# A change to a kernel

A Trainium2 kernel in raw Bass. Each change is traced through the code before it is run; then its result is given, and at the end why.

## The inputs

From the reference program:

~~~python
kernel_name = 'mk_decoder_postln_d1_seqx_r8_bbb4d6'
~~~

The reference program's inputs, by name, type and shape:

~~~text
x: float32 [16, 128, 128]
ctx_1024: float32 [16, 128, 128]
L0_attn_ln_gamma: float32 [128]
L0_attn_ln_beta: float32 [128]
L0_attn_w_qkv: float32 [128, 3072]
L0_attn_w_out: float32 [1024, 128]
L0_attn_b_out: float32 [128]
L0_ffn_gate_w: float32 [128, 8]
L0_ffn_gate_b: float32 [8]
L0_ffn_w1: float32 [8, 128, 512]
L0_ffn_b1: float32 [8, 512]
L0_ffn_w2: float32 [8, 512, 128]
L0_ffn_b2: float32 [8, 128]
L0_ffn_ln_g: float32 [128]
L0_ffn_ln_b: float32 [128]
~~~

## The kernel

This version passes the check below. Parts that the changes do not touch are left out, as marked.

~~~python
import math
from contextlib import ExitStack
import concourse.bass as bass
from concourse import mybir
F32 = mybir.dt.float32
F32R = mybir.dt.float32r
U32 = mybir.dt.uint32
ALU = mybir.AluOpType
ACT = mybir.ActivationFunctionType
AX = mybir.AxisListType
B, N, D = 16, 128, 128
H, HD = 16, 64
PAIRS = H // 2
QUADS = H // 4
E, F = 8, 512
FT = F // 128
CHUNK = 512
BLOCK = 512
NBLOCKS = B * N // BLOCK
TPB = BLOCK // N
WCOLS = E * F // B
EPS = 1e-5
INV_TEMP = 1.0 / 0.9
CROSS_SCALE = float(D) ** -0.5
CHUNKS = [0, 2 * CHUNK, CHUNK, 3 * CHUNK, 4 * CHUNK, 5 * CHUNK]
ROPE_CHUNKS = 4
COS, SIN = 0, 1
def head_of(t, j):
    return 4 * (t // 2) + j, t % 2
def made(count, most):
    return min(count, most) if isinstance(count, int) else count
class Count:
    def __init__(self, register, times=1, plus=0):
        self.register, self.times, self.plus = register, times, plus
    def __add__(self, n):
        return Count(self.register, self.times, self.plus + n)
    def __sub__(self, n):
        return self + -n
    def __mul__(self, n):
        return Count(self.register, self.times * n, self.plus * n)
    __radd__, __rmul__ = __add__, __mul__
def at(n):
    if isinstance(n, int):
        return n
    value = n.register * n.times if n.times != 1 else n.register
    return value + n.plus if n.plus else value
class Turn:
    def __init__(self, i, parity):
        self.i, self.parity, self.b = i, parity, 2 * i + parity
    def has(self, k):
        return not isinstance(self.b, int) or 0 <= self.b + k < B
    def ring(self, k):
        return (self.parity + k) % 2
def turns(eng, iteration):
    for b in range(-3, 4):
        iteration(Turn(b // 2, b % 2))
    with eng.Fori(0, B // 2 - 4) as i:
        iteration(Turn(Count(i, 1, 2), 0))
        iteration(Turn(Count(i, 1, 2), 1))
    for b in range(B - 4, B + 3):
        iteration(Turn(b // 2, b % 2))
def drained(b, slot):
    return (b, slot) if isinstance(b, int) and b >= B else None
def after(eng, sem, count):
    if not isinstance(count, int) or count > 0:
        eng.wait_ge(sem, at(count))
def decoder_kernel(nc, x, ctx_kv, ln_gamma, ln_beta, w_qkv, w_out, b_out, gate_w, gate_b,
                   w1, b1, w2, b2, ffn_g, ffn_b, rope, masks, out):
    with ExitStack() as stack:
        def sb(name, shape, dt=F32):
            return stack.enter_context(nc.sbuf_tensor(name, shape, dt))
        def sem(name):
            return stack.enter_context(nc.semaphore(name))
        gates_dram = nc.dram_tensor("gates_by_expert", (E, B * N), F32, kind="Internal").ap()
        ps = stack.enter_context(nc.psum_tensor("ps", [128, 8, 512], F32))
# ... lines 76 to 84 left out
        fin_ps = ps[:, 7, :]
# ... lines 86 to 90 left out
        ropes = sb("ropes", [128, 2, 2, HD])
# ... lines 92 to 94 left out
        bout_bc = sb("bout_bc", [128, D])
        gateb_bc = sb("gateb_bc", [128, E])
        ffng_bc = sb("ffng_bc", [128, D])
        ffnb_bc = sb("ffnb_bc", [128, D])
# ... lines 99 to 105 left out
        wout = sb("wout", [128, PAIRS, D])
# ... lines 107 to 109 left out
        x_all = sb("x_all", [128, B, D])
# ... lines 111 to 144 left out
        gates_bc = rotT[:, :, :, :, :].rearrange("p r q a b -> p (r q a b)").rearrange("p (e n) -> p e n", e=E)
        weighted = [probs[:, n, :, :].rearrange("p a b -> p (a b)") for n in range(2)]
        acc = probs[:, 2, :, :].rearrange("p a b -> p (a b)")
        logits = sb("logits", [128, B, E])
        top = sb("top", [128, B, 8])
# ... lines 150 to 154 left out
        gatesT = headsT[0:E, :, :, :].rearrange("p r a b -> p (r a b)")
        z1 = v_sb[:, 0, 0:BLOCK].rearrange("p (t d) -> p t d", t=TPB)
        z2 = v_sb[:, 0, BLOCK:2 * BLOCK].rearrange("p (t d) -> p t d", t=TPB)
        res = v_sb[:, 1, 0:BLOCK].rearrange("p (t d) -> p t d", t=TPB)
        class Norm:
            def __init__(self, name, tiles=1):
                self.stats = sb(name + "_stats", [128, tiles, 6])
                self.mv = sb(name + "_mv", [128, tiles, 2])
                self.veps = sb(name + "_veps", [128, tiles])
                self.rstd = sb(name + "_rstd", [128, tiles])
                self.s_stats = sem(name + "_stats_made")
                self.s_mv = sem(name + "_moments_made")
                self.s_veps = sem(name + "_veps_made")
                self.s_rstd = sem(name + "_rstd_made")
            def moments(self, dve, tiles, n):
                k = len(tiles)
                for t, tile in enumerate(tiles):
                    dve.bn_stats(self.stats[:, t, :], tile).then_inc(self.s_stats, 1)
                dve.wait_ge(self.s_stats, at(k * n))
                dve.memset(hold[:, :], 0.0)
                for t in range(k):
                    dve.bn_aggr(self.mv[:, t, :], self.stats[:, t, :]).then_inc(self.s_mv, 1)
                dve.wait_ge(self.s_mv, at(k * n))
                dve.tensor_scalar(self.veps[:, 0:k], self.mv[:, :, 1], EPS, None,
                                  ALU.add).then_inc(self.s_veps, 1)
            def root(self, pool, n):
                pool.wait_ge(self.s_veps, at(n))
                k = self.rstd.shape[1]
                pool.tensor_tensor(self.rstd[:, :], self.veps[:, :], half[:, :].to_broadcast([128, k]),
                                   ALU.pow).then_inc(self.s_rstd, 1)
        norm_x, norm_1, norm_2 = Norm("norm_x"), Norm("norm_1"), Norm("norm_2")
        norm_f, norm_3 = Norm("norm_f", TPB), Norm("norm_3", TPB)
        s_x = [sem("x_first_loaded"), sem("x_rest_loaded")]
        s_first = sem("ident_and_vectors_loaded")
        s_rope = sem("rope_tables_loaded")
        s_const = sem("other_consts_loaded")
        s_wqkv = [sem(f"wqkv_chunk_{c}_loaded") for c in range(6)]
        s_ctx = [sem("ctx_even_loaded"), sem("ctx_odd_loaded")]
        s_w = [sem("w_even_loaded"), sem("w_odd_loaded")]
        s_turned = sem("three_transposed")
        s_x2T = sem("x2_transposed")
        s_proj = sem("proj_made")
        s_rotT = sem("rot_transposed")
        s_scores = sem("scores_made")
        s_probsT = sem("probs_transposed")
        s_pv = sem("pv_made")
        s_attn = sem("attn_out_made")
        s_dots = sem("cross_dots_made")
        s_cprobsT = sem("cross_probs_transposed")
        s_cross = sem("cross_out_made")
        s_vecT = sem("vec_transposed")
        s_vec = sem("vec_cols_made")
        s_half = sem("half_set")
        s_wqkv_lo = [sem("wqkv_even_lo_made"), sem("wqkv_odd_lo_made")]
# ... lines 209 to 235 left out
        s_xn_lo = sem("xn_lo_made")
        s_x2_kept = sem("x2_kept")
        s_x2_lo = sem("x2_lo_made")
        s_w_lo = sem("w_lo_made")
        s_logits = sem("logits_made")
        s_gsteps = sem("gating_steps_done")
        s_gexp = sem("gate_exp_made")
        s_gatesT = sem("gates_transposed")
        s_gatesT_sb = sem("gatesT_copied")
        s_gates_out = sem("gates_stored")
        s_gbc = [sem(f"gates_bc_loaded_{e}") for e in range(E)]
        s_h = sem("hidden_made")
        s_gelu = sem("gelu_made")
        s_g_lo = sem("gelu_lo_made")
        s_oe = sem("expert_out_made")
        s_b2 = sem("b2_part_made")
        s_weighted = sem("expert_weighted")
        s_acc = sem("experts_summed")
        s_fin = sem("moe_transposed")
        s_z = sem("ffn_normalised")
        s_affine = sem("ffn_affine_made")
        s_res = sem("final_normalised")
        s_out = sem("out_stored")
        block = stack.enter_context(nc.Block())
        def bcast(v):
            return v.rearrange("(a n) -> a n", a=1).to_broadcast([128, v.shape[0]])
        def store(sp, k):
            sp.wait_ge(s_res, at(k + 1))
            sp.dma_start(out[bass.ds(at(TPB * k), TPB)].rearrange("b p d -> p b d"), res).then_inc(s_out, 16)
        @block.sync
        def _(sp):
            sp.sem_inc(s_out, 16)
            x_t = x.rearrange("b p d -> p b d")
            sp.dma_start(x_all[:, 0:2, :], x_t[:, 0:2, :]).then_inc(s_x[0], 16)
            for c, col in enumerate(CHUNKS):
                sp.dma_start(wqkv_in[c], w_qkv[:, col:col + CHUNK]).then_inc(s_wqkv[c], 16)
            sp.dma_start(x_all[:, 2:B, :], x_t[:, 2:B, :]).then_inc(s_x[1], 16)
            others = [(bout_bc[:, :], bcast(b_out)), (wout[:, :, :], w_out.rearrange("(t p) d -> p t d", p=128)),
                      (cmask[:, :], masks[1]), (iota8[:, :], masks[2][:, 0:E]), (gateb_bc[:, :], bcast(gate_b)),
                      (ffng_bc[:, :], bcast(ffn_g)), (ffnb_bc[:, :], bcast(ffn_b)), (gatew[:, :], gate_w),
                      (b2_rows[:, :], b2)]
            assert 16 * len(others) == CONSTS
            for dst, src in others:
                sp.dma_start(dst, src).then_inc(s_const, 16)
            def iteration(t):
                if t.has(0):
                    r, b = t.ring(0), t.b
                    after(sp, s_w_lo, b - 1)
                    sp.dma_start(w_stage[:, r, 0, :],
                                 w1[at(t.i), :, r * WCOLS:(r + 1) * WCOLS]).then_inc(s_w[r], 16)
                    sp.dma_start(w_stage[:, r, 1, :].rearrange("p (f d) -> p f d", d=D),
                                 w2[at(t.i), r * 2 * 128:(r + 1) * 2 * 128, :].rearrange("(f p) d -> p f d", p=128)
                                 ).then_inc(s_w[r], 16)
                if t.has(-1):
                    r = t.ring(-1)
                    after(sp, s_cross, t.b - 2)
                    sp.dma_start(ctx_in[:, r, :], ctx_kv[at(t.b - 1)]).then_inc(s_ctx[r], 16)
            turns(sp, iteration)
            sp.wait_ge(s_gatesT_sb, 1)
            sp.dma_start(gates_dram[:, 0:BLOCK], gatesT[:, 0:BLOCK]).then_inc(s_gates_out, 16)
            sp.wait_ge(s_gates_out, 16)
            def gates_of(k):
                for e in range(E):
                    after(sp, s_weighted, E * (k - 1) + e + 1)
                    sp.dma_start(gates_bc[:, e, :],
                                 gates_dram[e:e + 1, bass.ds(at(BLOCK * k), BLOCK)].to_broadcast([128, BLOCK])
                                 ).then_inc(s_gbc[e], 16)
            gates_of(0)
            sp.wait_ge(s_gatesT_sb, NBLOCKS)
            sp.dma_start(gates_dram[:, BLOCK:B * N], gatesT[:, BLOCK:B * N]).then_inc(s_gates_out, 16)
            sp.wait_ge(s_gates_out, 32)
            with sp.Fori(0, NBLOCKS - 1) as k:
                gates_of(Count(k, 1, 1))
                store(sp, Count(k))
            store(sp, NBLOCKS - 1)
            sp.wait_ge(s_out, 16 * (NBLOCKS + 1))
        @block.scalar
        def _(act):
            for dst, src in [(ident[:, :], masks[0]), (vec_rows[0:1, :], ln_gamma.rearrange("(a n) -> a n", a=1)),
                             (vec_rows[1:2, :], ln_beta.rearrange("(a n) -> a n", a=1)),
                             (vec_rows[2:2 + E * FT, :], b1.rearrange("e (f p) -> (e f) p", p=128))]:
                act.dma_start(dst, src).then_inc(s_first, 16)
            act.dma_start(ropes[:, :, :, :], rope).then_inc(s_rope, 16)
            def wqkv_high(c):
                act.wait_ge(s_wqkv[c], 16)
                act.activation(wqkv_hi[:, c, :], wqkv_in[c], ACT.Copy).then_inc(s_wqkv_hi, 1)
            wqkv_high(0)
            wqkv_high(1)
            act.wait_ge(s_vec, 1)
            def gelu(k, s):
                act.wait_ge(s_h, at(E * FT * k + s + 1))
                after(act, s_g_lo, E * FT * k + s - 1)
                after(act, s_oe, E * FT * k + s - 3)
                b1_col = vec_cols[:, 2 + s:3 + s]
                act.activation(g_f[s % 2], h_ps[s % 4], ACT.Gelu, bias=b1_col).then_inc(s_gelu, 1)
                act.activation(g_hi[:, s % 4, :], h_ps[s % 4], ACT.Gelu, bias=b1_col).then_inc(s_gelu, 1)
            early = {(B + 1, 2): 0, (B + 1, 3): 1, (B + 2, 0): 2, (B + 2, 1): 3, (B + 2, 3): 4}
            def drain(b, slot):
                if drained(b, slot) in early:
                    gelu(0, early[b, slot])
            def exps(b, t):
                act.wait_ge(s_negmax, at(4 * b + t + 1))
                after(act, s_probsT, 4 * (b - 1) + t + 1)
                for h in range(4):
                    e = act.activation(probs[:, t, h, :], score_ps[t % 2][:, h * N:(h + 1) * N], ACT.Exp,
                                       bias=negmax[:, t, h:h + 1], accum_out=den[:, t, h:h + 1])
                e.then_inc(s_exp, 1)
            def probsT_copy(b, t):
                act.wait_ge(s_probsT, at(4 * b + t + 1))
                after(act, s_pv, 2 * b + t // 2)
                act.activation(probsT[:, t % 2, :, :].rearrange("p a b -> p (a b)"), probsT_ps,
                               ACT.Copy).then_inc(s_probsT_sb, 1)
            def rotT_copy(b, r, c):
                act.wait_ge(s_rotT, at(4 * b + c + 1))
                act.activation(rotT[:, r, c % 2, 4 * (c // 2):4 * (c // 2) + 4, :],
                               turn_ps.rearrange("p (a b) -> p a b", a=4), ACT.Copy).then_inc(s_rotT_sb, 1)
            def iteration(t):
# ... lines 353 to 368 left out
                drain(b, 0)
                if isinstance(b, int) and b == -2:
                    for c in range(2, 6):
                        wqkv_high(c)
# ... lines 373 to 421 left out
        def _(pool):
            pool.wait_ge(s_half, 1)
            def wqkv_low(c):
                pool.wait_ge(s_wqkv_hi, c + 1)
                pool.tensor_tensor(wqkv_lo[:, c, :], wqkv_in[c], wqkv_hi[:, c, :],
                                   ALU.subtract).then_inc(s_wqkv_lo[1], 1)
            def gate_exp(part):
                pool.wait_ge(s_gsteps, GATE_STEPS * part + GATE_DIFF)
                n0, n1 = ROUTED[part]
                pool.tensor_tensor(pair_g[:, 1, n0:n1], euler[:, :].to_broadcast([128, n1 - n0]), pair_g[:, 0, n0:n1],
                                   ALU.pow).then_inc(s_gexp, 1)
            def rotate(b, c):
                pool.wait_ge(s_roped, at(4 * b + c + 1))
                after(pool, s_rotT, 4 * b + c - 1)
                o = rot[:, c % 2, :].rearrange("p (h s j) -> p h s j", s=2, j=HD // 2)
                co = rope_cos[:, c % 2, :].rearrange("p (h s j) -> p h s j", s=2, j=HD // 2)
                si = rope_sin[:, c % 2, :].rearrange("p (h s j) -> p h s j", s=2, j=HD // 2)
                pool.tensor_tensor(o[:, :, 0, :], co[:, :, 0, :], si[:, :, 1, :], ALU.add)
                pool.tensor_tensor(o[:, :, 1, :], co[:, :, 1, :], si[:, :, 0, :], ALU.add).then_inc(s_rot, 1)
            def normalise(b, t):
                pool.wait_ge(s_rden, at(4 * b + t + 1))
                pool.tensor_tensor(probs[:, t, :, :], probs[:, t, :, :],
                                   rden[:, t, :].unsqueeze(2).to_broadcast([128, 4, N]),
                                   ALU.mult).then_inc(s_probs, 1)
            def iteration(t):
                b = t.b
                if t.has(-1):
                    normalise(b - 1, 3)
                if t.has(-3):
                    norm_2.root(pool, b - 2)
                if t.has(1):
                    rotate(b + 1, 0)
# ... lines 454 to 457 left out
                if t.has(2):
                    pool.wait_ge(s_xn, at(2 * (b + 3)))
                    pool.tensor_tensor(xn_lo[:, t.ring(2), :], xn_f[:, t.ring(2), :], xn_hi[:, t.ring(2), :],
                                       ALU.subtract).then_inc(s_xn_lo, 1)
                if t.has(-3):
                    pool.wait_ge(s_x2, at(b - 2))
                    pool.tensor_copy(x_all[:, bass.ds(at(b - 3), 1), :], x2[:, t.ring(-3), :].unsqueeze(1)).then_inc(s_x2_kept, 1)
                if t.has(0):
                    normalise(b, 1)
                if t.has(3):
                    norm_x.root(pool, b + 4)
                if isinstance(b, int) and b == -3:
                    wqkv_low(1)
                if isinstance(b, int) and b == -2:
                    wqkv_low(3)
                    wqkv_low(5)
                if t.has(1):
                    rotate(b + 1, 2)
                if t.has(-1):
                    norm_1.root(pool, b)
                if t.has(0):
                    normalise(b, 2)
                if t.has(-3):
                    pool.wait_ge(s_x2T_sb, at(2 * (b - 2)))
                    pool.tensor_tensor(x2T_lo[:, bass.ds(at((b - 3) * N), N)], x2T[:, bass.ds(at((b - 3) * N), N)],
                                       x2T_hi[:, bass.ds(at((b - 3) * N), N)], ALU.subtract).then_inc(s_x2_lo, 1)
                if t.has(1):
                    rotate(b + 1, 3)
                if t.has(3):
                    if isinstance(b, int) and b == -3:
                        pool.wait_ge(s_const, CONSTS)
                    pool.wait_ge(s_xc, at(b + 4))
                    pool.tensor_tensor(x_all[:, bass.ds(at(b + 3), 1), :], x_all[:, bass.ds(at(b + 3), 1), :],
                                       bout_bc[:, :].unsqueeze(1), ALU.add).then_inc(s_biased, 1)
                if t.has(0):
                    pool.wait_ge(s_w_hi, at(b + 1))
                    pool.tensor_tensor(w_lo[:, :, bass.ds(at(b * WCOLS), WCOLS)], w_stage[:, t.ring(0), :, :],
                                       w_hi[:, :, bass.ds(at(b * WCOLS), WCOLS)], ALU.subtract).then_inc(s_w_lo, 1)
                if drained(b, 3) == (B, 3):
                    gate_exp(0)
            turns(pool, iteration)
            gate_exp(1)
            def sum_expert(k, e):
                pool.wait_ge(s_weighted, at(E * k + e + 1))
                pool.wait_ge(s_acc, at(E * k + e))
                pool.tensor_tensor(acc, acc, weighted[e % 2], ALU.add).then_inc(s_acc, 1)
            def finish(k):
                norm_f.root(pool, k + 1)
                pool.wait_ge(s_z, at(4 * k + 4))
                pool.tensor_tensor(z2, z1, ffng_bc[:, :].unsqueeze(1).to_broadcast([128, TPB, D]),
                                   ALU.mult).then_inc(s_affine, 1)
                pool.wait_ge(s_affine, at(3 * k + 1))
                pool.tensor_tensor(z2, z2, ffnb_bc[:, :].unsqueeze(1).to_broadcast([128, TPB, D]),
                                   ALU.add).then_inc(s_affine, 1)
                pool.wait_ge(s_affine, at(3 * k + 2))
                pool.tensor_tensor(z2, z2, x_all[:, bass.ds(at(TPB * k), TPB), :], ALU.add).then_inc(s_affine, 1)
                norm_3.root(pool, k + 1)
            def block_of(k, first):
                for e in range(1, E):
                    if e == 2 and not first:
                        finish(k - 1)
                    sum_expert(k, e)
            block_of(0, True)
            with pool.Fori(0, NBLOCKS - 1) as k:
                block_of(Count(k, 1, 1), False)
            finish(NBLOCKS - 1)
        @block.vector
        def _(dve):
            dve.memset(euler[:, :], math.e)
            dve.memset(half[:, :], -0.5).then_inc(s_half, 1)
            def rope_products(b, c):
                dve.wait_ge(s_proj, at(6 * b + c + 1))
                after(dve, s_rot, 4 * b + c - 1)
                p = proj_ps[c % 2].rearrange("p (h j) -> p h j", j=HD)
                for kind, dst in ((COS, rope_cos), (SIN, rope_sin)):
                    table = ropes[:, c % 2, kind, :].unsqueeze(1).to_broadcast([128, CHUNK // HD, HD])
                    ins = dve.tensor_tensor(dst[:, c % 2, :].rearrange("p (h j) -> p h j", j=HD), p, table, ALU.mult)
                ins.then_inc(s_roped, 1)
            def row_max(b, t):
                dve.wait_ge(s_scores, at(4 * b + t + 1))
                dve.tensor_reduce(negmax[:, t, :], score_ps[t % 2].rearrange("p (h k) -> p h k", h=4), AX.X,
                                  ALU.max, negate=True).then_inc(s_negmax, 1)
            def recip(b, t):
                dve.wait_ge(s_exp, at(4 * b + t + 1))
                dve.reciprocal(rden[:, t, :], den[:, t, :]).then_inc(s_rden, 1)
            def heads_copy(b, r, o):
                dve.wait_ge(s_pv, at(2 * b + o + 1))
                dve.tensor_copy(headsT[:, r, 4 * o:4 * o + 4, :].rearrange("p a b -> p (a b)"),
                                pv_ps).then_inc(s_heads, 1)
            def normed(norm, n, dst, src):
                dve.wait_ge(norm.s_rstd, at(n))
                return dve.tensor_scalar(dst, src, norm.mv[:, 0, 0:1], norm.rstd[:, 0:1], ALU.subtract, ALU.mult)
            def gate_step(n, ins):
                ins.then_inc(s_gsteps, 1)
                dve.wait_ge(s_gsteps, n)
            def two_largest(part):
                n, (n0, n1) = GATE_STEPS * part, ROUTED[part]
                dve.wait_ge(s_logits, part + 1)
                lg = logits[:, n0:n1, :]
                gate_step(n + 1, dve.tensor_tensor(lg, logits_ps[part][:, n0 * E:n1 * E].rearrange("p (t e) -> p t e", e=E),
                                                   gateb_bc[:, :].unsqueeze(1).to_broadcast([128, n1 - n0, E]), ALU.add))
                gate_step(n + 2, dve.tensor_scalar(lg, lg, INV_TEMP, None, ALU.mult))
                for t in range(n0, n1):
                    ins = dve.max(top[:, t, :], logits[:, t, :])
                gate_step(n + 3, ins)
            def largest_experts(part):
                n, (n0, n1) = GATE_STEPS * part, ROUTED[part]
                gate_step(n + 4, dve.tensor_tensor(pair_g[:, 0, n0:n1], top[:, n0:n1, 1], top[:, n0:n1, 0], ALU.subtract))
                for t in range(n0, n1):
                    ins = dve.max_index(top_at[:, t, :], top[:, t, :], logits[:, t, :])
                gate_step(n + 5, ins)
                gate_step(n + 6, dve.tensor_copy(top_atf[:, n0:n1, :], top_at[:, n0:n1, 0:2]))
            def gate_pair(part):
                n, (n0, n1) = GATE_STEPS * part, ROUTED[part]
                dve.wait_ge(s_gexp, part + 1)
                d, e, g0, g1 = (pair_g[:, j, n0:n1] for j in range(4))
                gate_step(n + 7, dve.tensor_scalar(d, e, 1.0, None, ALU.add))
                gate_step(n + 8, dve.reciprocal(g0, d))
                gate_step(n + 9, dve.tensor_tensor(g1, e, g0, ALU.mult))
            def gates_of(part):
                n, (n0, n1) = GATE_STEPS * part, ROUTED[part]
                full = [128, n1 - n0, E]
                for j in range(2):
                    ins = dve.tensor_tensor(hot[:, j, n0:n1, :], iota8[:, :].unsqueeze(1).to_broadcast(full),
                                            top_atf[:, n0:n1, j:j + 1].to_broadcast(full), ALU.is_equal)
                gate_step(n + 10, ins)
                for j in range(2):
                    ins = dve.tensor_tensor(hot[:, j, n0:n1, :], hot[:, j, n0:n1, :],
                                            pair_g[:, 2 + j, n0:n1].unsqueeze(2).to_broadcast(full), ALU.mult)
                gate_step(n + 11, ins)
                gate_step(n + 12, dve.tensor_tensor(gates[:, n0:n1, :], hot[:, 0, n0:n1, :], hot[:, 1, n0:n1, :], ALU.add))
            def gates_copy(k):
                dve.wait_ge(s_gatesT, at(k + 1))
                dve.tensor_copy(gatesT[:, k * BLOCK:(k + 1) * BLOCK], gatesT_ps[k][0:E, :]).then_inc(s_gatesT_sb, 1)
            def gelu_low(k, s):
                dve.wait_ge(s_gelu, at(2 * (E * FT * k + s) + 2))
                after(dve, s_oe, E * FT * k + s - 3)
                dve.tensor_tensor(g_lo[:, s % 4, :], g_f[s % 2], g_hi[:, s % 4, :],
                                  ALU.subtract).then_inc(s_g_lo, 1)
            early = {(B + 1, 3): 0, (B + 2, 0): 1, (B + 2, 1): 2, (B + 2, 2): 3, (B + 2, 3): 4}
            def drain(b, slot):
# ... lines 599 to 612 left out
            def wqkv_low(c):
                dve.wait_ge(s_wqkv_hi, c + 1)
                dve.tensor_tensor(wqkv_lo[:, c, :], wqkv_in[c], wqkv_hi[:, c, :],
                                  ALU.subtract).then_inc(s_wqkv_lo[0], 1)
            def iteration(t):
                b = t.b
# ... lines 619 to 622 left out
                if t.has(-3):
                    dve.wait_ge(s_cross, at(b - 2))
                    dve.wait_ge(s_crden, at(b - 2))
                    dve.scalar_tensor_tensor(y2[:, :], small_ps, cden[:, 1:2], x1[:, t.ring(-3), :], ALU.mult,
                                             ALU.add).then_inc(s_y2, 1)
                    dve.wait_ge(s_y2, at(b - 2))
                    norm_2.moments(dve, [y2[:, :]], b - 2)
# ... lines 630 to 642 left out
                if t.has(-2):
                    dve.wait_ge(s_dots, at(b - 1))
                    dve.tensor_tensor(cdots[:, :], small_ps, cmask[:, :], ALU.add).then_inc(s_cdots, 1)
                    dve.wait_ge(s_cdots, at(b - 1))
                    dve.tensor_reduce(cneg[:, 0:1], cdots[:, :], AX.X, ALU.max, negate=True).then_inc(s_cmax, 1)
                    dve.wait_ge(s_cmax, at(b - 1))
                    dve.tensor_scalar(cneg[:, 1:2], cneg[:, 0:1], CROSS_SCALE, None, ALU.mult).then_inc(s_cneg, 1)
                drain(b, 1)
                if t.has(0):
# ... lines 652 to 656 left out
                if t.has(3):
                    if isinstance(b, int):
                        dve.wait_ge(s_x[0 if b + 3 < 2 else 1], 16)
                    norm_x.moments(dve, [x_all[:, bass.ds(at(b + 3), 1), :].rearrange("p a d -> p (a d)")], b + 4)
                if t.has(0):
                    recip(b, 2)
                if t.has(1):
                    rope_products(b + 1, 3)
                if t.has(-1):
                    dve.wait_ge(s_attn, at(b))
                    dve.wait_ge(s_biased, at(b))
                    dve.tensor_tensor(y1[:, :], small_ps, x_all[:, bass.ds(at(b - 1), 1), :].rearrange("p a d -> p (a d)"),
                                      ALU.add).then_inc(s_y1, 1)
                    dve.wait_ge(s_y1, at(b))
                    norm_1.moments(dve, [y1[:, :]], b)
# ... lines 672 to 674 left out
                if t.has(3):
                    after(dve, s_turned, b + 2)
                    normed(norm_x, b + 4, xc[:, t.ring(3), :],
                           x_all[:, bass.ds(at(b + 3), 1), :].rearrange("p a d -> p (a d)")).then_inc(s_xc, 1)
                if t.has(-1):
                    normed(norm_1, b, x1[:, t.ring(-1), :], y1[:, :]).then_inc(s_x1, 1)
                if t.has(-2):
                    dve.wait_ge(s_cexp, at(b - 1))
                    dve.reciprocal(cden[:, 1:2], cden[:, 0:1]).then_inc(s_crden, 1)
                if t.has(0):
                    recip(b, 3)
                drain(b, 3)
                if isinstance(b, int) and b == -3:
                    dve.wait_ge(s_vecT, 1)
                    dve.tensor_copy(vec_cols[:, :], probsT_ps[:, 0:2 + E * FT]).then_inc(s_vec, 1)
                    wqkv_low(0)
                if isinstance(b, int) and b == -2:
                    wqkv_low(2)
                    wqkv_low(4)
                    dve.wait_ge(s_rope, 16)
                    dve.wait_ge(s_const, CONSTS)
            turns(dve, iteration)
            def weigh(k, e):
                dve.wait_ge(s_oe, at(E * FT * k + FT * (e + 1)))
                dve.wait_ge(s_gbc[e], at(16 * (k + 1)))
                after(dve, s_acc, E * k + e - 1)
                dve.tensor_tensor(weighted[e % 2], oe_ps[e % 2], gates_bc[:, e, :], ALU.mult).then_inc(s_weighted, 1)
                if e == 0:
                    dve.wait_ge(s_weighted, at(E * k + 1))
                    dve.wait_ge(s_b2, at(k + 1))
                    after(dve, s_fin, k)
                    dve.tensor_tensor(acc, weighted[0], b2_ps, ALU.add).then_inc(s_acc, 1)
            def finish_stats(k):
                dve.wait_ge(s_fin, at(k + 1))
                norm_f.moments(dve, [fin_ps[:, n * N:(n + 1) * N] for n in range(TPB)], k + 1)
            def finish_norm(k):
                dve.wait_ge(norm_f.s_rstd, at(k + 1))
                for n in range(TPB):
                    dve.tensor_scalar(z1[:, n, :], fin_ps[:, n * N:(n + 1) * N], norm_f.mv[:, n, 0:1],
                                      norm_f.rstd[:, n:n + 1], ALU.subtract, ALU.mult).then_inc(s_z, 1)
            def finish_stats2(k):
                dve.wait_ge(s_affine, at(3 * k + 3))
                norm_3.moments(dve, [z2[:, n, :] for n in range(TPB)], k + 1)
            def finish_norm2(k):
                dve.wait_ge(norm_3.s_rstd, at(k + 1))
                dve.wait_ge(s_out, at(16 * (k + 1)))
                for n in range(TPB):
                    ins = dve.tensor_scalar(res[:, n, :], z2[:, n, :], norm_3.mv[:, n, 0:1],
                                            norm_3.rstd[:, n:n + 1], ALU.subtract, ALU.mult)
                ins.then_inc(s_res, 1)
            def step(k, s):
                gelu_low(k, s)
                if s % FT == 2 and s > FT:
                    weigh(k, s // FT - 1)
            for s in range(len(early), E * FT):
                step(0, s)
                if s == 9:
                    two_largest(1)
                if s == 11:
                    largest_experts(1)
                if s == 13:
                    gate_pair(1)
                if s == 15:
                    gates_of(1)
                if s == 19:
                    gates_copy(NBLOCKS - 1)
            with dve.Fori(0, NBLOCKS - 1) as i:
                k = Count(i, 1, 1)
                for s in range(E * FT):
                    step(k, s)
                    if s == 2:
                        weigh(k - 1, E - 1)
                    if s == 9:
                        finish_stats(k - 1)
                    if s == 12:
                        finish_norm(k - 1)
                    if s == 17:
                        finish_stats2(k - 1)
                    if s == 20:
                        finish_norm2(k - 1)
            k = NBLOCKS - 1
            weigh(k, E - 1)
            finish_stats(k)
            finish_norm(k)
            finish_stats2(k)
            finish_norm2(k)
        @block.tensor
        def _(pe):
            pe.wait_ge(s_first, 16 * 4)
            pe.transpose(probsT_ps[:, 0:2 + E * FT], vec_rows[:, :], ident[0:2 + E * FT, 0:2 + E * FT]).then_inc(s_vecT, 1)
            def project(b, r, c):
                if c == 0:
                    pe.wait_ge(s_xn_lo, at(b + 1))
                if c < 2:
                    after(pe, s_v, 2 * b + c - 1)
                else:
                    pe.wait_ge(s_roped, at(4 * b + c - 1))
                if isinstance(b, int) and b == 0:
                    pe.wait_ge(s_wqkv_lo[c % 2], c // 2 + 1)
                pe.matmul(proj_ps[c % 2], xn_hi[:, r, :], wqkv_hi[:, c, :], start=True, stop=False)
                pe.matmul(proj_ps[c % 2], xn_hi[:, r, :], wqkv_lo[:, c, :], start=False, stop=False)
                pe.matmul(proj_ps[c % 2], xn_lo[:, r, :], wqkv_hi[:, c, :], start=False,
                          stop=True).then_inc(s_proj, 1)
            def turned_copied(b):
                after(pe, s_x1ctxT_sb, made(b - 1, B))
                after(pe, s_xn, made(2 * (b + 3), 2 * B))
            def transpose_rot(b, c):
                pe.wait_ge(s_rot, at(4 * b + c + 1))
                after(pe, s_rotT_sb, 4 * b + c)
                if c == 0 and isinstance(b, int):
                    turned_copied(b - 1)
                if c == 1:
# ... lines 787 to 794 left out
            def turn_three(t):
                b = t.b
                after(pe, s_rotT_sb, made(4 * b + 3, 4 * B))
                if isinstance(b, int):
                    after(pe, s_cprobsT_sb, made(b - 2, B))
                    turned_copied(b - 1)
# ... lines 801 to 809 left out
            def scores(b, r, t):
                pe.wait_ge(s_rotT_sb, at(4 * b + (2 if t < 2 else 4)))
                after(pe, s_exp, 4 * b + t - 1)
                for j in range(4):
                    pair, side = head_of(t, j)
                    rows = slice(HD * side, HD * side + HD)
                    ins = pe.matmul(score_ps[t % 2][:, j * N:(j + 1) * N], rotT[rows, r, 0, pair, :],
                                    rotT[rows, r, 1, pair, :], start=True, stop=True)
                ins.then_inc(s_scores, 1)
            def transpose_probs(b, t):
                pe.wait_ge(s_probs, at(4 * b + t + 1))
                after(pe, s_probsT_sb, 4 * b + t)
                for j in range(4):
                    ins = pe.transpose(probsT_ps[:, j * N:(j + 1) * N], probs[:, t, j, :], ident[:, :])
                ins.then_inc(s_probsT, 1)
            def values(b, r, o):
                pe.wait_ge(s_probsT_sb, at(4 * b + 2 * o + 2))
                pe.wait_ge(s_v, at(2 * b + 2))
                after(pe, s_heads, 2 * b + o)
                for j in range(8):
                    quad = 2 * o + j % 2
                    pair, side = head_of(quad, j // 2)
                    h = 2 * pair + side
                    ins = pe.matmul(pv_ps[HD * side:HD * side + HD, (j // 2) * N:(j // 2 + 1) * N],
                                    v_sb[:, r, h * HD:(h + 1) * HD], probsT[:, quad % 2, j // 2, :],
                                    start=True, stop=True)
                ins.then_inc(s_pv, 1)
            def hidden(k, s):
                e, f = s // FT, s % FT
                after(pe, s_gelu, 2 * (E * FT * k + s - 3))
                if isinstance(k, int) and k == 0 and s == 3:
                    pe.wait_ge(s_gatesT_sb, 3)
                hi, lo = (w[:, 0, s * 128:(s + 1) * 128] for w in (w_hi, w_lo))
                x_hi, x_lo = (a[:, bass.ds(at(BLOCK * k), BLOCK)] for a in (x2T_hi, x2T_lo))
                pe.matmul(h_ps[s % 4], hi, x_hi, start=True, stop=False)
                pe.matmul(h_ps[s % 4], hi, x_lo, start=False, stop=False)
                pe.matmul(h_ps[s % 4], lo, x_hi, start=False, stop=True).then_inc(s_h, 1)
            def expert_out(k, s):
                e, f = s // FT, s % FT
                pe.wait_ge(s_g_lo, at(E * FT * k + s + 1))
                if f == 0:
                    after(pe, s_weighted, E * k + e - 1)
                    if isinstance(k, int) and k == 0 and e < 2:
                        pe.wait_ge(s_gatesT_sb, e + 1)
                hi, lo = (w[:, 1, s * 128:(s + 1) * 128] for w in (w_hi, w_lo))
                pe.matmul(oe_ps[e % 2], hi, g_hi[:, s % 4, :], start=(f == 0), stop=False)
                pe.matmul(oe_ps[e % 2], lo, g_hi[:, s % 4, :], start=False, stop=False)
                pe.matmul(oe_ps[e % 2], hi, g_lo[:, s % 4, :], start=False, stop=(f == FT - 1)).then_inc(s_oe, 1)
            def step(k, s):
                hidden(k, s)
                if s >= LAG:
                    expert_out(k, s - LAG)
                elif not isinstance(k, int):
                    expert_out(k - 1, E * FT - LAG + s)
            def router(part):
                n0, n1 = ROUTED[part]
                pe.wait_ge(s_x2T_sb, 2 * n1)
                for n in range(n0, n1):
                    ins = pe.matmul(logits_ps[part][:, n * E:(n + 1) * E], x2T[:, n * N:(n + 1) * N], gatew[:, :],
                                    start=True, stop=True)
                ins.then_inc(s_logits, 1)
            def transpose_gates(k):
                pe.wait_ge(s_gsteps, GATE_STEPS * (1 if TPB * k < ROUTED[0][1] else 2))
                for n in range(TPB):
                    ins = pe.transpose(gatesT_ps[k][0:E, n * N:(n + 1) * N], gates[:, TPB * k + n, :], ident[:, :])
                ins.then_inc(s_gatesT, 1)
            early = {(B + 1, 0): 0, (B + 1, 1): 1, (B + 1, 2): 2, (B + 2, 0): 3, (B + 2, 1): 4, (B + 2, 3): 5}
            def drain(b, slot):
                here = drained(b, slot)
                if here == (B + 1, 0):
                    pe.wait_ge(s_x2_lo, TPB)
                    pe.wait_ge(s_w_lo, B)
                if here == (B + 1, 3):
                    for k in range(NBLOCKS - 1):
                        transpose_gates(k)
                if here in early:
                    step(0, early[here])
            def iteration(t):
# ... lines 888 to 899 left out
                if t.has(-3):
                    pe.wait_ge(s_cprobsT_sb, at(b - 2))
                    after(pe, s_y1, made(b - 1, B))
                    pe.matmul(small_ps, cprobsT[:, :], ctx_in[:, t.ring(-3), :], start=True, stop=True).then_inc(s_cross, 1)
                if t.has(1):
                    project(b + 1, t.ring(1), 0)
# ... lines 906 to 916 left out
                if t.has(-2):
                    pe.wait_ge(s_x1ctxT_sb, at(b - 1))
                    after(pe, s_y2, b - 2)
                    pe.matmul(small_ps, x1ctxT[:, 0, :], x1ctxT[:, 1, :], start=True, stop=True).then_inc(s_dots, 1)
                if t.has(1):
                    project(b + 1, t.ring(1), 2)
# ... lines 923 to 932 left out
                if t.has(-1):
                    pe.wait_ge(s_heads, at(2 * b))
                    after(pe, s_cdots, b - 1)
                    if isinstance(b, int) and b == 1:
                        pe.wait_ge(s_const, CONSTS)
                    for p in range(PAIRS):
                        ins = pe.matmul(small_ps, headsT[:, t.ring(-1), p, :], wout[:, p, :], start=(p == 0),
                                        stop=(p == PAIRS - 1))
                    ins.then_inc(s_attn, 1)
                if t.has(-3):
                    pe.wait_ge(s_x2, at(b - 2))
                    after(pe, s_rotT_sb, made(4 * (b + 1) + 1, 4 * B))
                    if isinstance(b, int):
                        turned_copied(b)
                    pe.transpose(turn_ps[:, 0:N], x2[:, t.ring(-3), :], ident[:, :]).then_inc(s_x2T, 1)
# ... lines 948 to 962 left out
            def transpose_sum(k):
                pe.wait_ge(s_acc, at(E * (k + 1)))
                for n in range(TPB):
                    ins = pe.transpose(fin_ps[:, n * N:(n + 1) * N], acc[:, n * N:(n + 1) * N], ident[:, :])
                ins.then_inc(s_fin, 1)
            def add_b2(k):
                after(pe, s_acc, E * (k - 1) + 1)
                pe.matmul(b2_ps, b2_rows[:, :], gatesT[:, bass.ds(at(BLOCK * k), BLOCK)], start=True,
                          stop=True).then_inc(s_b2, 1)
            for s in range(len(early), E * FT):
                step(0, s)
# ... lines 974 to 977 left out
                    router(1)
                if s == 18:
                    transpose_gates(NBLOCKS - 1)
            pe.wait_ge(s_x2_lo, B)
            pe.wait_ge(s_gatesT_sb, NBLOCKS)
            with pe.Fori(0, NBLOCKS - 1) as i:
                k = Count(i, 1, 1)
                for s in range(E * FT):
                    step(k, s)
                    if s == 4:
                        add_b2(k)
                    if s == 6:
                        transpose_sum(k - 1)
            k = NBLOCKS - 1
            for s in range(E * FT - LAG, E * FT):
                expert_out(k, s)
            transpose_sum(k)
LAG = 3
CONSTS = 16 * 9
ROUTED = [(0, B - TPB), (B - TPB, B)]
GATE_STEPS = 12
GATE_DIFF = 4
_INS = ['x', 'ctx_1024', 'L0_attn_ln_gamma', 'L0_attn_ln_beta', 'L0_attn_w_qkv', 'L0_attn_w_out', 'L0_attn_b_out',
        'L0_ffn_gate_w', 'L0_ffn_gate_b', 'L0_ffn_w1', 'L0_ffn_b1', 'L0_ffn_w2', 'L0_ffn_b2', 'L0_ffn_ln_g',
        'L0_ffn_ln_b']
def shape_constants():
    import numpy as np
    inv = (1.0 / 10000.0 ** (np.arange(0, HD, 2, dtype=np.float32) / np.float32(HD))).astype(np.float32)
    angle = np.arange(N, dtype=np.float32)[:, None] * inv[None, :]
    sin, cos = np.sin(angle), np.cos(angle)
    table = np.stack([np.concatenate([cos, cos], 1), np.concatenate([sin, -sin], 1)], 1)
    rope = np.stack([table * np.float32(HD ** -0.5), table], 1).astype(np.float32)
    masks = np.zeros((3, 128, 128), np.float32)
    masks[0] = np.eye(128)
    masks[1] = np.triu(np.ones((128, 128)), 1) * -1e10
    masks[2] = np.arange(128)[None, :]
    return {"rope": rope, "masks": masks}
def kernel(**inputs):
    import numpy as _np
    import concourse.bacc as _bacc
    from concourse import mybir as _mybir
    from concourse.bass_utils import run_bass_kernel_spmd as _run
    nc = _bacc.Bacc("TRN2", target_bir_lowering=False, num_devices=1)
    arrays, args = {}, []
    given = [(name, _np.ascontiguousarray(inputs[name])) for name in _INS] + list(shape_constants().items())
    for name, a in given:
        arrays[f"in_{name}_dram"] = a
        args.append(nc.dram_tensor(f"in_{name}_dram", a.shape, _mybir.dt.from_np(a.dtype), kind="ExternalInput").ap())
    args.append(nc.dram_tensor("out_0_dram", (B, N, D), F32, kind="ExternalOutput").ap())
# ... lines 1027 to 1030 left out
~~~

## The check

Each version is built for the chip and then run in the instruction-level simulator with its race detector on. The run must end, and the outputs must be finite and agree with the reference within bounds. A version can fail by a data race, a semaphore race, a deadlock, NaN or inf, wrong values, a read of memory that it has not written, or a refusal by the build. The simulator fills memory that was never written with NaN and refuses most reads of bytes that still belong to an earlier tile.

## Change 1, to the kernel above

~~~diff
--- before.py
+++ after.py
@@ -187,6 +187,7 @@
         s_x = [sem("x_first_loaded"), sem("x_rest_loaded")]
         s_first = sem("ident_and_vectors_loaded")
         s_rope = sem("rope_tables_loaded")
+        s_bout = sem("b_out_loaded")
         s_const = sem("other_consts_loaded")
         s_wqkv = [sem(f"wqkv_chunk_{c}_loaded") for c in range(6)]
         s_ctx = [sem("ctx_even_loaded"), sem("ctx_odd_loaded")]
@@ -252,8 +253,9 @@
         s_weighted = sem("expert_weighted")
         s_acc = sem("experts_summed")
         s_fin = sem("moe_transposed")
-        s_z = sem("ffn_normalised")
-        s_affine = sem("ffn_affine_made")
+        s_shifted = sem("residual_shifted")
+        s_z = sem("ffn_scaled")
+        s_y3 = sem("ffn_residual_added")
         s_res = sem("final_normalised")
         s_out = sem("out_stored")
         block = stack.enter_context(nc.Block())
@@ -269,8 +271,11 @@
             sp.dma_start(x_all[:, 0:2, :], x_t[:, 0:2, :]).then_inc(s_x[0], 16)
             for c, col in enumerate(CHUNKS):
                 sp.dma_start(wqkv_in[c], w_qkv[:, col:col + CHUNK]).then_inc(s_wqkv[c], 16)
+                if c == 1:
+                    sp.dma_start(ropes[:, :, :, :], rope).then_inc(s_rope, 16)
+            sp.dma_start(bout_bc[:, :], bcast(b_out)).then_inc(s_bout, 16)
             sp.dma_start(x_all[:, 2:B, :], x_t[:, 2:B, :]).then_inc(s_x[1], 16)
-            others = [(bout_bc[:, :], bcast(b_out)), (wout[:, :, :], w_out.rearrange("(t p) d -> p t d", p=128)),
+            others = [(wout[:, :, :], w_out.rearrange("(t p) d -> p t d", p=128)),
                       (cmask[:, :], masks[1]), (iota8[:, :], masks[2][:, 0:E]), (gateb_bc[:, :], bcast(gate_b)),
                       (ffng_bc[:, :], bcast(ffn_g)), (ffnb_bc[:, :], bcast(ffn_b)), (gatew[:, :], gate_w),
                       (b2_rows[:, :], b2)]
@@ -315,7 +320,6 @@
                              (vec_rows[1:2, :], ln_beta.rearrange("(a n) -> a n", a=1)),
                              (vec_rows[2:2 + E * FT, :], b1.rearrange("e (f p) -> (e f) p", p=128))]:
                 act.dma_start(dst, src).then_inc(s_first, 16)
-            act.dma_start(ropes[:, :, :, :], rope).then_inc(s_rope, 16)
             def wqkv_high(c):
                 act.wait_ge(s_wqkv[c], 16)
                 act.activation(wqkv_hi[:, c, :], wqkv_in[c], ACT.Copy).then_inc(s_wqkv_hi, 1)
@@ -485,7 +489,7 @@
                     rotate(b + 1, 3)
                 if t.has(3):
                     if isinstance(b, int) and b == -3:
-                        pool.wait_ge(s_const, CONSTS)
+                        pool.wait_ge(s_bout, 16)
                     pool.wait_ge(s_xc, at(b + 4))
                     pool.tensor_tensor(x_all[:, bass.ds(at(b + 3), 1), :], x_all[:, bass.ds(at(b + 3), 1), :],
                                        bout_bc[:, :].unsqueeze(1), ALU.add).then_inc(s_biased, 1)
@@ -501,26 +505,24 @@
                 pool.wait_ge(s_weighted, at(E * k + e + 1))
                 pool.wait_ge(s_acc, at(E * k + e))
                 pool.tensor_tensor(acc, acc, weighted[e % 2], ALU.add).then_inc(s_acc, 1)
-            def finish(k):
-                norm_f.root(pool, k + 1)
-                pool.wait_ge(s_z, at(4 * k + 4))
-                pool.tensor_tensor(z2, z1, ffng_bc[:, :].unsqueeze(1).to_broadcast([128, TPB, D]),
-                                   ALU.mult).then_inc(s_affine, 1)
-                pool.wait_ge(s_affine, at(3 * k + 1))
-                pool.tensor_tensor(z2, z2, ffnb_bc[:, :].unsqueeze(1).to_broadcast([128, TPB, D]),
-                                   ALU.add).then_inc(s_affine, 1)
-                pool.wait_ge(s_affine, at(3 * k + 2))
-                pool.tensor_tensor(z2, z2, x_all[:, bass.ds(at(TPB * k), TPB), :], ALU.add).then_inc(s_affine, 1)
-                norm_3.root(pool, k + 1)
-            def block_of(k, first):
-                for e in range(1, E):
-                    if e == 2 and not first:
-                        finish(k - 1)
+            pool.wait_ge(s_x2_kept, B)
+            for k in range(NBLOCKS):
+                pool.tensor_tensor(x_all[:, TPB * k:TPB * (k + 1), :], x_all[:, TPB * k:TPB * (k + 1), :],
+                                   ffnb_bc[:, :].unsqueeze(1).to_broadcast([128, TPB, D]), ALU.add).then_inc(s_shifted, 1)
+            for e in range(1, E):
+                sum_expert(0, e)
+            def block_of(k, last):
+                for e in range(1, E - 1 if last else E):
+                    if e == 2:
+                        norm_f.root(pool, k)
+                    if e == 5:
+                        norm_3.root(pool, k)
                     sum_expert(k, e)
-            block_of(0, True)
-            with pool.Fori(0, NBLOCKS - 1) as k:
-                block_of(Count(k, 1, 1), False)
-            finish(NBLOCKS - 1)
+            with pool.Fori(0, NBLOCKS - 2) as i:
+                block_of(Count(i, 1, 1), False)
+            block_of(NBLOCKS - 1, True)
+            norm_f.root(pool, NBLOCKS)
+            norm_3.root(pool, NBLOCKS)
         @block.vector
         def _(dve):
             dve.memset(euler[:, :], math.e)
@@ -692,6 +694,7 @@
                     wqkv_low(2)
                     wqkv_low(4)
                     dve.wait_ge(s_rope, 16)
+                if isinstance(b, int) and b == 0:
                     dve.wait_ge(s_const, CONSTS)
             turns(dve, iteration)
             def weigh(k, e):
@@ -707,13 +710,21 @@
             def finish_stats(k):
                 dve.wait_ge(s_fin, at(k + 1))
                 norm_f.moments(dve, [fin_ps[:, n * N:(n + 1) * N] for n in range(TPB)], k + 1)
-            def finish_norm(k):
+            def finish_scale(k):
+                for n in range(TPB):
+                    ins = dve.scalar_tensor_tensor(z1[:, n, :], fin_ps[:, n * N:(n + 1) * N], norm_f.mv[:, n, 0:1],
+                                                   ffng_bc[:, :], ALU.subtract, ALU.mult)
+                ins.then_inc(s_z, 1)
+            def finish_residual(k):
                 dve.wait_ge(norm_f.s_rstd, at(k + 1))
+                dve.wait_ge(s_z, at(k + 1))
                 for n in range(TPB):
-                    dve.tensor_scalar(z1[:, n, :], fin_ps[:, n * N:(n + 1) * N], norm_f.mv[:, n, 0:1],
-                                      norm_f.rstd[:, n:n + 1], ALU.subtract, ALU.mult).then_inc(s_z, 1)
+                    ins = dve.scalar_tensor_tensor(z2[:, n, :], z1[:, n, :], norm_f.rstd[:, n:n + 1],
+                                                   x_all[:, bass.ds(at(TPB * k + n), 1), :].rearrange("p a d -> p (a d)"),
+                                                   ALU.mult, ALU.add)
+                ins.then_inc(s_y3, 1)
             def finish_stats2(k):
-                dve.wait_ge(s_affine, at(3 * k + 3))
+                dve.wait_ge(s_y3, at(k + 1))
                 norm_3.moments(dve, [z2[:, n, :] for n in range(TPB)], k + 1)
             def finish_norm2(k):
                 dve.wait_ge(norm_3.s_rstd, at(k + 1))
@@ -738,6 +749,7 @@
                     gates_of(1)
                 if s == 19:
                     gates_copy(NBLOCKS - 1)
+            dve.wait_ge(s_shifted, NBLOCKS)
             with dve.Fori(0, NBLOCKS - 1) as i:
                 k = Count(i, 1, 1)
                 for s in range(E * FT):
@@ -747,15 +759,21 @@
                     if s == 9:
                         finish_stats(k - 1)
                     if s == 12:
-                        finish_norm(k - 1)
+                        finish_scale(k - 1)
+                    if s == 15:
+                        finish_residual(k - 1)
                     if s == 17:
                         finish_stats2(k - 1)
-                    if s == 20:
+                    if s == 21:
                         finish_norm2(k - 1)
             k = NBLOCKS - 1
             weigh(k, E - 1)
+            dve.wait_ge(s_weighted, E * (k + 1))
+            dve.wait_ge(s_acc, E * k + E - 1)
+            dve.tensor_tensor(acc, acc, weighted[(E - 1) % 2], ALU.add).then_inc(s_acc, 1)
             finish_stats(k)
-            finish_norm(k)
+            finish_scale(k)
+            finish_residual(k)
             finish_stats2(k)
             finish_norm2(k)
         @block.tensor
@@ -993,7 +1011,7 @@
                 expert_out(k, s)
             transpose_sum(k)
 LAG = 3
-CONSTS = 16 * 9
+CONSTS = 16 * 8
 ROUTED = [(0, B - TPB), (B - TPB, B)]
 GATE_STEPS = 12
 GATE_DIFF = 4
~~~

### Trace

1. The diff, hunk by hunk.
   - New semaphore `s_bout`. `s_affine` goes, and `s_shifted` and `s_y3` arrive.
   - SP loads `ropes` after chunk 1 and `bout_bc` on `s_bout`. `others` loses one entry. ACT loses its rope load.
   - Pool's wait at b == -3 moves from `s_const` to `s_bout`.
   - Pool loses `finish`. It gains four in-place adds of `ffnb_bc` into `x_all`, `norm_f.root` at e == 2, `norm_3.root` at e == 5, and a last block without e = 7.
   - DVE waits for `s_const` at b == 0 instead of -2.
   - `finish_norm` splits into `finish_scale` (`fin_ps` to `z1`, `s_z`) and `finish_residual` (`z1`, `x_all` to `z2`, `s_y3`). `finish_stats2` waits on `s_y3`.
   - DVE waits for `s_shifted` before its loop. The finish pieces sit at s = 9, 12, 15, 17, 21. A last `acc` add is made on DVE.
   - `CONSTS` becomes 16 * 8.

2. Constants. `others` now holds wout, cmask, iota8, gateb, ffng, ffnb, gatew, b2: eight entries, so 128 matches `16 * len(others) == CONSTS`. `bout_bc` is read by Pool only in the `s_biased` add, and `pool.wait_ge(s_bout, 16)` comes before the first one. `s_bout` has one DMA of 16.

3. Ropes. There is one DMA on `s_rope`. DVE waits for 16 at the end of turn b = -2, and the first `rope_products(b + 1, ...)` is at b = -1. This closes.

4. Does any DVE reader of the constants run before the moved wait? The printed uses are `cmask` in the block `t.has(-2)`, first at b = 2, `gateb_bc`, `iota8` in gating, at the drain or later, and `ffng_bc` in `finish_scale`, after all turns. The wait is at the end of b = 0. PE has its own wait at b == 1 before `wout`. Pool reads `ffnb_bc` after all turns. It has no direct `s_const` wait any more, but it has waited for late DVE results such as `s_rden` of b = 15, issued after DVE's wait for `s_const`. The order is transitive.

5. The shift of `x_all`. Pool waits `s_x2_kept >= 16`; `t.has(-3)` holds for 16 turns, each with one increment, so 16 is reachable and the copies have landed. DVE's reads of `x_all` for `y1` precede `s_y1`, and `x2` follows from them, so `s_x2_kept` covers them. DVE reads the shifted rows only after `dve.wait_ge(s_shifted, NBLOCKS)`, count 4, supplied by four adds. Pool reaches those adds before `sum_expert(0, 1)`, and they need nothing from DVE's later loop. This closes.

6. Operands. `finish_scale` has one PSUM tensor (`fin_ps`), `ffng_bc` in SBUF and a [128, 1] scalar. `finish_residual` has all of its inputs in SBUF across 128 partitions, starting in one quadrant. Both are legal on VectorE; the Trainium skill's PSUM page allows one PSUM tensor input.

7. Same-engine hazards. `finish_scale` reads `norm_f.mv`, and `moments` has waited `s_mv >= k * n`. `finish_residual` waits `s_z >= k + 1` before it reads `z1`; one increment per block matches. `finish_stats2` waits `s_y3 >= k + 1`. The next write of `z1` comes long after that wait.

8. `fin_ps` overwritten by PE: `transpose_sum(k)` waits `s_acc >= 8(k+1)`, which needs `weigh(k, 7)`. DVE issues that after `finish_residual(k - 1)` has waited for `s_z`. The read of block k-1 is therefore finished. This closes.

9. The last `acc` add. For k = 3: `weigh(3, 0)` brings `s_acc` to 25 and Pool's e = 1..6 bring it to 31. DVE waits for `E * k + E - 1` = 31 and `s_weighted >= 32`, then increments to 32, which `transpose_sum(3)` awaits. The counts agree.

10. Can the two roots be reached in time? DVE's loop, first trip, k = 1: `weigh(k, s // FT - 1)` runs at s = 6 (e 0), 10 (e 1), 14 (e 2), 18 (e 3), 22 (e 4), 26, 30. `finish_stats(0)` is at s = 9, residual at 15, stats2 at 17, norm2 at 21.
    Pool, k = 1: e = 1 waits `s_weighted >= 10`, given at s = 10. Then `norm_f.root(pool, 1)` waits for `norm_f.s_veps >= 1`, given at s = 9. So `norm_f.s_rstd` is 1 without anything later than s = 10, and `finish_residual(0)` at s = 15 proceeds.

11. Now `norm_3.root(pool, 1)`. It stands under `if e == 5:`, before `sum_expert(k, 5)` and after `sum_expert(k, 4)`. That sum waits `s_weighted >= E * k + e + 1` = 8 + 4 + 1 = 13. By s = 18 DVE has made weigh(1, 0..3), so `s_weighted` is 8 + 4 = 12. The thirteenth comes from `weigh(1, 4)` at s = 22.

12. DVE at s = 21 runs `step(1, 21)`, in which 21 % 4 = 1 so nothing is weighed, and then `finish_norm2(0)`: `dve.wait_ge(norm_3.s_rstd, at(k + 1))` = 1. Only Pool's `norm_3.root` increments `norm_3.s_rstd`, and this is its first call. Pool's stream holds that call behind the wait for `s_weighted >= 13`. DVE's stream holds `weigh(1, 4)` behind the wait for `norm_3.s_rstd >= 1`.

13. Could another increment break the cycle? `s_weighted` is incremented only in `weigh`, on DVE. The early and peeled weighs give block 0's: e = 0..6 in the s loop of block 0 and e = 7 at s == 2, exactly 8. (Omitted drain lines cover early steps s = 0..4, where `s > FT` with `s % FT == 2` never holds.) So 12 stands. The removed `finish(k - 1)` called `norm_3.root` before `sum_expert(k, 2)`, needing of the weighs of block k only those up to weigh(k, 1) at s = 10. That slack is gone.

14. Consequence: Pool and DVE block for ever in the first trip. PE and ACT stall behind `s_g_lo`, and SP waits at `store` for `s_res`.

15. Weighing: no race or bad count showed up on the way to this point, and operands and constants hold. The cycle between `s_weighted >= 13` and `norm_3.s_rstd >= 1` is certain on every schedule, as both are program-order facts. Forecast: a deadlock in block 1.

Verdict before the run: it deadlocks (chance of passing: 2 in 100).

### Result

The version deadlocked.

~~~text
DeadlockException: Deadlock detected!
simulate(): machine quiescent with 11 timeline(s) still parked — deadlock:
  Core 0: PL waits for DVE, DVE waits for PL.
  The program has branches, so an instruction said to be still to come may never run.
  Core 0: PL is stuck at I-1999 (EventSemaphore, just before kernel.py:507): expert_weighted (Sem202) is 12 and must be >= 13. DVE I-3190 (TensorTensor, kernel.py:704) adds 1 on each pass of its loop, and DVE is stuck in that loop at I-3427; 8 more instructions would add to it.
  Core 0: DVE is stuck at I-3427 (EventSemaphore, just before kernel.py:733): norm_3_rstd_made (Sem119) is 0 and must be >= 1. PL I-2002 (TensorTensor, kernel.py:183) would add 1, but comes 2 instructions after I-1999, where PL is stuck; 2 more instructions would add to it.
  Core 0: SP is stuck at I-6012 (FusedRegOps, just before kernel.py:266): final_normalised (Sem208) is 0 and must be >= 1. DVE I-3431 (TensorScalarPtr, kernel.py:733) would add 1, but comes 4 instructions after I-3427, where DVE is stuck; 1 more instruction would add to it.
  Core 0: PE is stuck at I-5881 (Matmult, kernel.py:873): gelu_lo_made (Sem199) is 54 and must be >= 55. DVE I-3162 (TensorTensor, kernel.py:597) adds 1 on each pass of its loop, and DVE is stuck in 
~~~

## Trying a fix

Step 12 names this cycle: PL needs `expert_weighted` 13 but has 12, while DVE needs `norm_3_rstd_made` 1 but has 0. The line `if e == 5:` set it off. The root must precede `sum_expert(k, 4)`, needing only 12; `finish_norm2` can then keep its slot.

~~~diff
--- before.py
+++ after.py
@@ -516,5 +516,5 @@
                     if e == 2:
                         norm_f.root(pool, k)
-                    if e == 5:
+                    if e == 4:
                         norm_3.root(pool, k)
                     sum_expert(k, e)
~~~

At e == 4 Pool has needed only `weigh(k, 3)` at s = 18, and `norm_3.s_veps` comes from s = 17, so the root completes without anything after DVE's wait at s = 21. The last block also reaches e == 4, and its counts stay 31 and 32. The remaining risk is a race in later blocks or the tail, which the deadlock kept from running; the recounted orders there hold. Chance of passing: 91 in 100.

The patched version passed the check.

The run confirms that both loops and the tail complete and that the outputs agree in the simulator; the patched version was not run on a chip. The patch cures the fault and gives up nothing that the change set out to do. "The root must precede `sum_expert(k, 4)`" holds only while `finish_norm2` stays at s = 21: moving that call to s = 22, after the step's weigh, would also break the cycle.

## Why change 1 failed

The deciding rule comes from the code and the message: each engine's stream stops at an unmet wait, so work placed behind a wait cannot supply what the other engine needs before it meets that wait. Before the change, `finish(k - 1)` ran `norm_3.root` ahead of `sum_expert(k, 2)`, which protected these lines. The cycle is in program order, so a chip would hang too (not run).

The trace in hindsight. The forecast was right. Steps 10 to 12 decided it, and step 13's count holds: the omitted `drain` lines on which it partly rested are borne out by the reported count. Step 14 also holds for SP, which was parked on `s_res`, and for PE, parked on `s_g_lo` at 54, which is 32 + 22 `gelu_low` increments. Step 5 rested partly on left-out lines for how `x2` follows from `s_y1`. The failing run stopped in block 1; that the last `acc` add and the end of the kernel complete is shown by the patched version.

To carry over. When work on one engine is split into pieces placed among a loop's steps on two engines, work out for each piece the semaphore counts that the waits ahead of it in its own stream need, and check that they can all be reached without any work that the other engine has placed behind its wait for that piece.
